# A change to a kernel

A Trainium2 kernel in raw Bass. Each change is traced through the code before it is run; then its result is given, and at the end why.

## The inputs

The reference program's inputs, by name, type and shape:

~~~text
L0_attn_x: float32 [4, 1024, 256]
L0_attn_W_theta: float32 [64, 256]
L0_attn_W_phi: float32 [64, 256]
L0_attn_W_g: float32 [256, 256]
L0_ffn_ln1_w: float32 [256]
L0_ffn_ln2_w: float32 [256]
L0_ffn_wqkv: float32 [384, 256]
L0_ffn_wo: float32 [256, 256]
L0_ffn_gate_w: float32 [8, 256]
L0_ffn_w13: float32 [8, 1024, 256]
L0_ffn_w2: float32 [8, 256, 512]
~~~

## The kernel

This version passes the check below. Parts that the changes do not touch are left out, as marked.

~~~python
# ... lines 1 to 3 stand in the diff
import concourse.bass as bass
from concourse import mybir
F32 = mybir.dt.float32
BF16 = mybir.dt.bfloat16
I32 = mybir.dt.int32
U32 = mybir.dt.uint32
ALU = mybir.AluOpType
ACT = mybir.ActivationFunctionType
AX = mybir.AxisListType
P = 128
NBATCH, SEQ, D = 4, 1024, 256
KD = D // P
TPB = SEQ // P
NTILE = NBATCH * TPB
LATENT = 64
NH, NKV, HD = 16, 4, 16
GRP = NH // NKV
QK = (NH + NKV) * HD
QKV = (NH + 2 * NKV) * HD
NE, TOPK, FFN = 8, 2, 512
KF = FFN // P
EPS = 1e-5
CH = 512
QR = SEQ // CH
# ... lines 28 to 30 left out
KPARTS = (3, 2, 1)
# ... lines 32 to 35 left out
NSTACK = 3
GROUPS = ((0,), (1,), (2,), (3,))
RW = D + 2
NOWHERE = 1 << 20
PAD_BLOCKS = 4
# ... lines 41 to 51 stand in the diff
NLEFT = max(LEFT) // P
assert all(n in (0, NLEFT * P) for n in LEFT)
MOST = 16
# ... lines 55 to 60 stand in the diff
        return [(jj, hh, 1, CH, (jj + 1) * P) for jj in range(TPR) for hh in range(GRP)]
    units = []
# ... lines 63 to 77 left out
HALF = TPB // 2
def gram_steps(b):
# ... lines 80 to 86 stand in the diff
    return [("scatter", gi, s, c) for s in range(TOPK) for c in range(len(GROUPS[gi]) * TPB)]
LATENCY, COLD, FIRST_ROWS = 0.05, 0.1, 4.0
DRAIN = {"PE": 0.15, "DVE": 0.08, "ACT": 0.11, "POOL": 0.04, "SP": 0.1}
# ... lines 90 to 105 left out
def work_of(step):
    stage, *at = step
    if stage == "gram":
        took = ("PE", 0.865 * TPB / gram_steps(at[0]))
# ... lines 110 to 118 left out
    if stage in ("score", "pv"):
        b, g, r, kt = at[:4]
        w = CH - max(kt * P - r * CH, 0)
        if stage == "score":
            n = heads_in(r, kt)[0]
            return ("PE", n * w / 2400 + 0.01), ("ACT", 0.06 + n * w / 1200)
# ... lines 125 to 133 stand in the diff
           "blockT", "up", "gatedT", "down")
WARM, WINDOW, WARM_TOOK, WARM_FROM = 0.8, 3.4, 0.22, 5.0
SPACING = 3.5
AHEAD = {"DVE": 1.7, "ACT": 1.9}
def plan():
    orders, steps, place = {e: [] for e in ENGINES}, [], {}
# ... lines 140 to 160 left out
        stage, b, i = step
        first = HALF // 2 if stage == "hT" else HALF
        return [(stage, b, i - 1)] if i == first else []
    def needs(step):
# ... lines 165 to 210 left out
        if stage in ("k_mm", "q1_mm", "q2_mm"):
# ... lines 212 to 281 left out
        if stage in ("rank", "wexp"):
# ... lines 283 to 307 left out
            return [scatter_steps(gi)[-1]] + [("blockT", b - NBLK), ("label", b - NBLK)] * (b >= NBLK)
# ... lines 309 to 312 left out
        if stage == "up":
            return [("blockT", b), ("fold", KD - 1, NE - 1), ("route", WORK[b][0], sum(route_steps(WORK[b][0])) - 1)] + gated_free(b) + (
                [("stage_even", b), ("stage_odd", b)] if b >= STAGED else [])
# ... lines 316 to 326 stand in the diff
        for i, step in enumerate(steps):
            yield first + (last - first) * i / max(len(steps) - 1, 1), step
    KTS = sum((r + 1) * TPR for r in range(QR))
    WHOLE = NKV * KTS
    def project(b):
        steps = [(0, ("load_x", b))]
        for half in range(2):
# ... lines 334 to 340 left out
        for half in range(2):
# ... lines 342 to 346 left out
    def close(b):
        steps = [("gate_h", b)] + [("xhat", b, j) for j in range(TPB)]
# ... lines 349 to 355 left out
    def sent(gi):
        steps = []
        for step in scatter_steps(gi):
# ... lines 359 to 373 left out
    def maxima():
        for n, (b, g) in enumerate(HEAD_GROUPS):
            steps = [s for r in range(QR) for s in [("max", b, g, r, u) for u in range(len(max_units(r)))] + [("maxT", b, g, r)]]
# ... lines 377 to 379 left out
    def stacks():
        for n, (b, g) in enumerate(HEAD_GROUPS):
            yield from spread_over((n - 1) * KTS - 6, (n - 1) * KTS, [("stack", b, g, c, qp) for c in range(QR) for qp in range(len(KPARTS))])
# ... lines 383 to 389 stand in the diff
    END = NBATCH * WHOLE
    streams = [(iter([(-1000.0, ("weights",))]), False), (iter([(-1000.0, ("pair",))]), False), (iter([(0.0, ("gate_wo",))]), False), (scores(), False), (((pv_at[s] + 1, s) for s in pvs), False), (masks(), False), (maxima(), False),
               (stacks(), False), (((pv_at["pv", *chunk_at(m), last_kt[m % QR]] + 2, ("pack", *chunk_at(m))) for m in range(NBATCH * NKV * QR)), False),
# ... lines 393 to 401 left out
    for stage in ("recip", "recip_store", "spread", "norm"):
        streams.append((iter([((b * KD + k + 1) * 2 * KTS + 3, (stage, b, k)) for b in range(NBATCH) for k in range(KD)]), False))
    for gi, g in enumerate(GROUPS):
        at = (g[-1] + 1) * WHOLE
# ... lines 406 to 415 left out
        at = (b + 1) * WHOLE
# ... lines 417 to 425 left out
        at = min(range(RING - n + 1), key=lambda i: max(empty[i:i + n]))
# ... lines 427 to 458 left out
        for engine in ENGINES:
# ... lines 460 to 499 left out
        for engine, pick in picks.items():
            if best is None or pick[1] < best[1][1]:
                best = engine, pick
        engine, (_, start, n, due, step, i) = best
# ... lines 504 to 537 left out
        if in_ring and engine in ("DVE", "ACT") and all(e not in ("DVE", "ACT") for e, _ in chain[i + 1:]):
# ... lines 539 to 545 left out
        self.engine, self.sem, self.passed = engine, sem, {}
    def wait_ge(self, name, n):
        if n > self.passed.get(name, 0):
            self.passed[name] = n
            self.engine.wait_ge(self.sem[name], n)
def slot(name, depth, m, parts=1):
    return f"{name}{m % depth}", 16 * parts * (m // depth + 1)
def mega_kernel(nc, x, wtheta, wphi, wgT, ln1, ln2, wqkvT, wo, woT, gateT, w13T, w2T,
                rope_q, rope_k, eye, tri, ids, out):
    with ExitStack() as ctx:
        orders, steps, place = plan()
        nth, last = {}, {}
        for step in steps:
            last[step[0]] = nth[step] = last.get(step[0], 0) + 1
        def sb(name, shape, dt=F32):
            return ctx.enter_context(nc.sbuf_tensor(name, shape, dt))[:]
        def carve(mem, sizes):
            at, views = 0, []
            for n in sizes:
                views.append(mem[:, at:at + n])
                at += n
            assert at <= mem.shape[1], (at, mem.shape)
            return views
        def grid(view, a):
            return view.rearrange("p (a b) -> p a b", a=a)
        w13_mem = sb("w13_mem", [P, KD * NE * 2 * FFN])
        w2_mem = sb("w2_mem", [P, NE * KF * D])
# ... lines 573 to 588 left out
        w13_s = w13_mem.rearrange("p (k n) -> p k n", k=KD)
        stack_n = (GRP + 1) * SEQ
        stack_mem = sb("stack_mem", [P, NSTACK * stack_n // 2])
        stack = [stack_mem.bitcast(BF16)[:, i * stack_n:(i + 1) * stack_n].rearrange("p (r h t) -> p r h t", r=QR, h=GRP + 1)
                 for i in range(NSTACK)]
        probs_mem = sb("probs_mem", [P, 2 * GRP * CH])
# ... lines 595 to 601 stand in the diff
        wo_s = sb("wo_s", [P, KD * (NE + D)]).rearrange("p (k n) -> p k n", k=KD)
        wo_in = attnT[:, 0, 0:KD * D].rearrange("p (k n) -> p k n", k=KD)
# ... lines 604 to 606 left out
        ident = sb("ident", [P, P])
# ... lines 608 to 610 left out
        before = sb("before", [P, P], BF16)
# ... lines 612 to 624 left out
        iota = sb("iota", [P, 32])
        iota128 = sb("iota128", [P, MOST + 1])
# ... lines 627 to 634 stand in the diff
        iota_left = sb("iota_left", [P, NLEFT])
        left_of = sb("left_of", [P, LAST * 3 * NE]).rearrange("p (g a e) -> p g a e", g=LAST, a=3)
        wt_f, wp_f = sets[1][0:LATENT, 0:D], sets[1][0:LATENT, D:2 * D]
        blocks = [sb(f"block{i}", [P, RW]) for i in range(NBLK)]
        blockT = [grid(sb(f"blockT{i}", [P, KD * P]), KD) for i in range(2)]
        gated = [sb(f"gated{i}", [P, FFN]) for i in range(2)]
        gatedT = [sb(f"gatedT{i}", [P, FFN]) for i in range(2)]
        def gated_of(w):
            return gated[w % 2] if w < STAGED else (gated + gatedT)[w % NGATED]
# ... lines 644 to 651 stand in the diff
        assert max(NB) * (NE - 1) <= 4 * n8
        routing = [carve(route_mem, route_sizes)] * len(GROUPS)
# ... lines 654 to 674 left out
        turn, free = {}, {}
        for step in steps:
# ... lines 677 to 686 left out
        rows = [nc.dram_tensor(f"routed{i}", [n * P + (LEFT + [0])[i + 1], RW], F32, kind="Internal").ap() for i, n in enumerate(NB)]
# ... lines 688 to 690 left out
        out_rows = out.rearrange("b n d -> (b n) d")
# ... lines 692 to 695 left out
        names = ["load_eye", "load_latent", "load_wg", "load_wqkv", "load_rope", "load_tri", "load_ids", "load_ln2", "load_wo", "load_gate",
                 "x_half0", "x_half1", "x1_store", "x1_load", "set", "ids", "carry_load", *[f"stack{i}_{c}" for i in range(NSTACK) for c in range(QR)],
                 "pair_mm", "xnT_mm", "gram_mm", "square_mm", "x1_mm", "hT_mm", "v_mm", "k_mm", "q1_mm", "q2_mm", "max_mm", "maxT_mm",
                 "score_mm", "pv_mm", "wo_mm", "gate_wo_mm", "rank_mm", "blockT_mm", "up_mm", "gatedT_mm", "down_mm",
                 "pair_out", "xnT_out", "gram_out", "square_out", "hT_out", "v_out", "split_hi", "split_mid", "exp", "pv_out", "gate_wo", "gate_h",
# ... lines 701 to 707 stand in the diff
        sem = {n: ctx.enter_context(nc.semaphore(n)) for n in names}
        def buffer_loaded(q, b, g, r):
            n = b * NKV + g
            for c in range(r + 1):
                q.wait_ge(f"stack{n % NSTACK}_{c}", 16 * 2 * len(KPARTS) * (n // NSTACK + 1))
# ... lines 713 to 729 left out
        def routed(gi, part):
            n = sum(sum(route_steps(i)) for i in range(gi))
            first, second, third = route_steps(gi)
# ... lines 733 to 735 left out
        def _(e):
            q = Queue(e, sem)
            def load_x(b):
                for i in range(2):
                    half = slice(i * TPB // 2, (i + 1) * TPB // 2)
# ... lines 741 to 768 left out
            for step in orders["SP"]:
# ... lines 770 to 811 left out
                elif stage == "pack":
                    b, g, r = at
                    m = chunk(b, g, r)
                    k, row = divmod(g * GRP * HD, P)
# ... lines 816 to 848 left out
                elif stage == "fill":
                    i, = at
                    m = nth[step] - 1
                    to = rows[LAST].rearrange("(n p) c -> p n c", p=P)[:, i * PAD_BLOCKS:min((i + 1) * PAD_BLOCKS, NB[LAST])]
# ... lines 853 to 865 left out
                elif stage == "w2":
# ... lines 867 to 869 left out
                    q.wait_ge(*slot("w2_load", 4, m - 4))
                    e.dma_start(w2_mem[:, ex * KF * D:(ex + 1) * KF * D].rearrange("p (k n) -> p k n", k=KF),
                                w2T[:, ex, :].rearrange("(k p) n -> p k n", p=P)).then_inc(sem[f"w2_load{m % 4}"], 16)
                elif stage == "fetch":
# ... lines 874 to 878 left out
                    if w >= NBLK:
# ... lines 880 to 886 stand in the diff
            q = Queue(e, sem)
            made = 0
            def setting():
                nonlocal made
                q.wait_ge("set", made)
                made += 1
            setting()
            e.memset(pad, 0.0).then_inc(sem["set"], 1)
            setting()
            e.memset(pad.bitcast(I32)[:, D:D + 1], NOWHERE).then_inc(sem["set"], 1)
            setting()
            e.memset(v1[:, :, :, :, HD:HD + 1], 1.0).then_inc(sem["set"], 1)
            for s in stack:
                setting()
                e.memset(s[STACK:STACK + NMAX, :, GRP, :], 1.0).then_inc(sem["set"], 1)
            setting()
            q.wait_ge("load_ids", 16)
            e.tensor_copy(hrow.bitcast(I32)[:, :, D], ids_s[:, 0:TPB]).then_inc(sem["set"], 1)
            setting()
            e.iota(iota, pattern=[[1, 32]], base=0, channel_multiplier=0, allow_small_or_imprecise_dtypes=True).then_inc(sem["set"], 1)
            setting()
            e.iota(iota128, pattern=[[P, MOST + 1]], base=0, channel_multiplier=0, allow_small_or_imprecise_dtypes=True).then_inc(sem["set"], 1)
            setting()
            e.memset(onesf, 1.0).then_inc(sem["set"], 1)
            setting()
# ... lines 912 to 917 stand in the diff
            e.memset(resets.rearrange("p (e t) -> p e t", e=NE)[:, :, 0:1], 0.0).then_inc(sem["set"], 1)
            for step in orders["POOL"]:
# ... lines 920 to 942 left out
                                    channel_multiplier=-1).then_inc(sem["mask"], 1)
# ... lines 944 to 951 left out
                    e.tensor_tensor(x1_late[:, j], x1_late[:, j], hrow[:, j, 0:D], ALU.add).then_inc(sem["base"], 1)
# ... lines 953 to 956 left out
                elif stage == "scatter":
# ... lines 958 to 971 left out
                    e.indirect_dma_start(rows[gi], bass.IndirectOffsetOnAxis(ap=places(gi)[0][s].bitcast(I32)[:, c:c + 1], axis=0),
                                         source, None).then_inc(sem[f"scatter{m % 6}"], 16)
# ... lines 974 to 992 stand in the diff
            for step in orders["ACT"]:
                stage, *at = step
                if stage == "pair":
                    q.wait_ge("pair_mm", 1)
                    e.activation(pairT, grid(turn[step][0], KD), ACT.Copy, scale=float(D) ** -0.5).then_inc(sem["pair_out"], 1)
# ... lines 998 to 1036 left out
                    e.activation(attnT.bitcast(BF16)[:, 0, j * D:(j + 1) * D], hrow[:, j, 0:D], ACT.Square, accum_out=sumsq[:, j:j + 1]).then_inc(sem["square_sum"], 1)
# ... lines 1038 to 1096 left out
                elif stage == "up" and at[1] == 0:
                    w, _ = at
                    q.wait_ge("up_mm", nth[step])
                    if w < STAGED:
                        q.wait_ge("gatedT_mm", w - 1)
                    elif w - NGATED >= STAGED:
                        q.wait_ge("down_mm", w - NGATED + 1)
                    else:
                        q.wait_ge("gatedT_mm" if w % NGATED < 2 else "down_mm", STAGED - (w % 2 == STAGED % 2))
# ... lines 1106 to 1124 stand in the diff
            made = {}
            def in_chain(name):
                q.wait_ge(name, made.get(name, 0))
                made[name] = made.get(name, 0) + 1
# ... lines 1129 to 1189 left out
            def route(gi):
                batches = GROUPS[gi]
                nt, nb = len(batches) * TPB, NB[gi]
                e1, e2, pos, tot, run_, wts, wk, small, jm, lpos, blk = routing[gi]
                lg = logits[:, gi % 2 * TPB:gi % 2 * TPB + nt]
                e1v, e2v, posv, totv, runv = (v.rearrange("p (e t) -> p t e", e=NE) for v in (e1, e2, pos, tot, run_))
# ... lines 1196 to 1202 left out
                def by_expert(v):
                    return v.unsqueeze(1).broadcast_to([P, nt, NE])
# ... lines 1205 to 1238 left out
                e.tensor_scalar(w2c, d, 1.0, 2.0, ALU.add, ALU.mult).then_inc(sem[n], 1)
# ... lines 1240 to 1245 left out
                yield
                q.wait_ge("rank_out", 2 * (gi + 1))
# ... lines 1248 to 1254 stand in the diff
                in_chain(n)
                e.tensor_tensor(run_, run_, tot, ALU.subtract).then_inc(sem[n], 1)
                yield
                in_chain(n)
                e.tensor_tensor(pos, pos, run_, ALU.add).then_inc(sem[n], 1)
                yield
                if gi:
                    old_first, old_end, old_n = (left_of[:, gi - 1, a] for a in range(3))
                    in_chain(n)
                    e.tensor_tensor(cnt, cnt, old_n, ALU.add).then_inc(sem[n], 1)
                    yield
# ... lines 1266 to 1276 stand in the diff
                yield
                in_chain(n)
                e.tensor_tensor_scan(endb, onesf[:, 0:NE], nblk, 0.0, ALU.mult, ALU.add).then_inc(sem[n], 1)
                yield
                in_chain(n)
                e.tensor_tensor(startb, endb, nblk, ALU.subtract).then_inc(sem[n], 1)
                yield
                if gi == LAST:
                    in_chain(n)
# ... lines 1286 to 1292 stand in the diff
                    in_chain(n)
                    e.tensor_scalar(taken, startb, -1.0, float(NB[gi]), ALU.mult, ALU.add).then_inc(sem[n], 1)
                    yield
                    in_chain(n)
                    e.scalar_tensor_tensor(taken, taken, 0.0, nblk, ALU.max, ALU.min).then_inc(sem[n], 1)
                    yield
                    in_chain(n)
                    e.tensor_scalar(taken, taken, float(P), None, ALU.mult).then_inc(sem[n], 1)
# ... lines 1301 to 1305 left out
                    e.tensor_tensor(number, cnt, taken, ALU.subtract).then_inc(sem[n], 1)
                    yield
                    in_chain(n)
                    e.tensor_tensor_scan(end, onesf[:, 0:NE], number, 0.0, ALU.mult, ALU.add).then_inc(sem[n], 1)
                    yield
                    in_chain(n)
                    e.tensor_tensor(first, end, number, ALU.subtract).then_inc(sem[n], 1)
                    yield
# ... lines 1314 to 1334 stand in the diff
                in_chain(n)
                e.tensor_tensor(e2, e2, pos, ALU.mult).then_inc(sem[n], 1)
                yield
                in_chain(n)
                e.tensor_reduce(q1, e1v, AX.X, ALU.add).then_inc(sem[n], 1)
                yield
                in_chain(n)
                e.tensor_reduce(q2, e2v, AX.X, ALU.add).then_inc(sem[n], 1)
# ... lines 1343 to 1349 left out
                if gi:
                    def of_left(v):
                        return v.unsqueeze(1).broadcast_to([P, NLEFT, NE])
                    m1, m2, m3 = (grid(v[:, 0:NLEFT * NE], NLEFT) for v in (e1, e2, tot))
                    rows_i = iota_left.unsqueeze(2).broadcast_to([P, NLEFT, NE])
# ... lines 1355 to 1358 left out
                    e.tensor_tensor(m2, rows_i, of_left(old_end), ALU.is_ge).then_inc(sem[n], 1)
                    yield
                    in_chain(n)
                    e.tensor_tensor(step_of, begin, old_first, ALU.subtract).then_inc(sem[n], 1)
                    yield
                    in_chain(n)
                    e.tensor_tensor(m1, m1, m2, ALU.subtract).then_inc(sem[n], 1)
                    yield
# ... lines 1367 to 1391 stand in the diff
                    yield
                    in_chain(n)
                    e.tensor_tensor(moved, moved, iota_left, ALU.add).then_inc(sem[n], 1)
                    yield
# ... lines 1396 to 1401 stand in the diff
                                ).then_inc(sem[n], 1)
                yield
                in_chain(n)
                e.tensor_reduce(acc, ended, AX.X, ALU.add).then_inc(sem[n], 1)
                yield
# ... lines 1407 to 1412 stand in the diff
                    chains[make, key] = make(*key)
                next(chains[make, key])
            for step in orders["DVE"]:
                stage, *at = step
                if stage == "prepare":
                    q.wait_ge("load_eye", 16)
                    e.tensor_copy(identb, ident).then_inc(sem["const"], 1)
# ... lines 1420 to 1444 left out
                elif stage == "x1":
                    b, i = at
                    to = x1[b % 2][:, 2 * i:2 * i + 2]
# ... lines 1448 to 1462 left out
                elif stage == "k_mm":
                    b, c = at
                    cols, n, bk = slice(c * CH, (c + 1) * CH), split_unit(b, c, 0), turn[step][0]
# ... lines 1466 to 1472 left out
                elif stage == "q2_mm":
                    b, c = at
                    cols, n = slice(c * CH, (c + 1) * CH), split_unit(b, c, 0)
                    first, second = turn["q1_mm", b, c][0], turn[step][0]
# ... lines 1477 to 1524 left out
                elif stage == "wo":
                    b, j = at
                    t = b * TPB + j
                    row = hgate[:, j, 0:NE + D]
# ... lines 1529 to 1552 left out
                elif stage == "rank":
                    gi, = at
                    bk, n8 = turn[step][0], len(GROUPS[gi]) * TPB * NE
# ... lines 1556 to 1570 left out
                    e.tensor_copy(blockT[w % 2], grid(turn[step][0][:, 0:KD * P], KD)).then_inc(sem["blockT_out"], 1)
                elif stage == "up":
                    w, half = at
                    if half == 0:
                        q.wait_ge("tanh", w + 1)
                        q.wait_ge("up_mm", nth[step])
                        e.scalar_tensor_tensor(gated_of(w), gated_of(w), 1.0, turn[step][0], ALU.add, ALU.mult).then_inc(sem["gated"], 1)
                    else:
                        q.wait_ge("up_mm", nth[step])
                        q.wait_ge("gated", 2 * w + 1)
                        e.tensor_tensor(gated_of(w), turn[step][0], gated_of(w), ALU.mult).then_inc(sem["gated"], 1)
# ... lines 1582 to 1588 stand in the diff
                    w, = at
                    gi, c = WORK[w]
# ... lines 1591 to 1600 stand in the diff
            offset = {}
            for step in orders["PE"]:
                stage, *at = step
                if step in turn:
                    bk, emptied_at = turn[step]
# ... lines 1606 to 1623 left out
                elif stage == "gram":
                    b, i = at
                    to = gram_parts(b)
# ... lines 1627 to 1630 left out
                elif stage == "square":
                    b, second = at
# ... lines 1633 to 1685 left out
                elif stage == "max":
# ... lines 1687 to 1693 left out
                    for c in range(nh):
# ... lines 1695 to 1697 left out
                        to = bk[:, CH:CH + w] if r else bk[:, c * pitch:c * pitch + w]
# ... lines 1699 to 1752 left out
                elif stage == "up":
                    w, half = at
                    gi, c = WORK[w]
                    q.wait_ge("blockT_out", w + 1)
# ... lines 1757 to 1788 stand in the diff
def rope_tables():
    inv_freq = (np.float32(1.0) / np.power(np.float32(THETA), np.arange(0, HD, 2, dtype=np.float32) / np.float32(HD))).astype(np.float32)
# ... lines 1791 to 1821 left out
~~~

## The check

Each version is built for the chip and then run in the instruction-level simulator with its race detector on. The run must end, and the outputs must be finite and agree with the reference within bounds. A version can fail by a data race, a semaphore race, a deadlock, NaN or inf, wrong values, a read of memory that it has not written, or a refusal by the build. The simulator fills memory that was never written with NaN and refuses most reads of bytes that still belong to an earlier tile. The race detector takes semaphore waits and drains, with what follows from them, as order. Queue order serves between TensorE's matmuls and transposes, except in the row-tile case below; on another engine it does not order a compute instruction's write after an earlier compute instruction's read, whatever the distance. It also counts as data races, when nothing orders them, two engines on one PSUM bank and 32-partition quadrant, reads included; two matmuls from different row tiles of one tiling mode into one bank and quadrant; and two Pool instructions in which different Q7 cores both read or both write the same 16 partitions, the cores being counted from each operand's start partition. A wait on an engine's compute instruction covers its earlier compute instructions. Most reads of SBUF or PSUM bytes last written under another tensor's name are refused, padding included.

## Change 1, to the kernel above

~~~diff
--- before.py
+++ after.py
@@ -1,3 +1,4 @@
+import itertools
 from collections import deque
 from contextlib import ExitStack
 import numpy as np
@@ -41,11 +42,12 @@
 NBLK, NYOUT, NLABEL = 4, 3, 8
 NSLOT, NGATED = 4, 4
 LAST = len(GROUPS) - 1
+HB = P // 2
 def split_rows():
     blocks, left = [], [0]
     for gi, g in enumerate(GROUPS):
         n = left[-1] + TOPK * len(g) * SEQ
-        blocks.append((n + NE * (P - 1)) // P if gi == LAST else -(-(n - NE * (P - 1)) // P))
+        blocks.append(-(-((n + NE * (HB - 1)) // HB) // 2) if gi == LAST else -(-(n - NE * (P - 1)) // P))
         left.append(n - blocks[-1] * P)
     return blocks, left[:-1]
 NB, LEFT = split_rows()
@@ -55,6 +57,10 @@
 assert all(LEFT[gi] + len(g) * SEQ <= MOST * P for gi, g in enumerate(GROUPS))
 WORK = [(gi, c) for gi in range(len(GROUPS)) for c in range(NB[gi])]
 STAGED = sum(NB[:2])
+HALVES = (LEFT[LAST] + TOPK * len(GROUPS[LAST]) * SEQ + NE * (HB - 1)) // HB
+SURE = -(-(LEFT[LAST] + TOPK * len(GROUPS[LAST]) * SEQ - NE * HB) // P)
+MIXED = len(WORK) - NB[LAST] + SURE
+NHALF = 2 * (NB[LAST] - SURE)
 HEAD_GROUPS = [(b, g) for b in range(NBATCH) for g in range(NKV)]
 def max_units(r):
     if r:
@@ -80,7 +86,7 @@
     return KD if b else TPB
 PROJECT_DUE = ((-900, -800), (-2, 24), (8, 36), (20, 48))
 def route_steps(gi):
-    return 14, 3 + 1 + 3 + 2 * (gi > 0) + 4 + (2 if gi == LAST else 13) + 6 + (0 if not gi else 8 if gi == LAST else 14), 3
+    return 14, 3 + 1 + 3 + 2 * (gi > 0) + 4 + (12 if gi == LAST else 13) + 6 + 14 * (gi > 0), 3 + 7 * (gi == LAST)
 def scatter_steps(gi):
     return new_rows(gi) + [("scatter", gi, TOPK, c) for c in range(NLEFT * (gi > 0))]
 def new_rows(gi):
@@ -125,9 +131,20 @@
         last = kt == KEYS[r][-1]
         return (("PE", 0.23 + w / 600), ("ACT", 0.49)) if last else (("PE", 0.23 + w / 600),)
     if stage == "up":
-        took = 1.72 if at[0] < STAGED else 1.82
+        took = 1.72 if at[0] < STAGED else 1.82 if at[0] < MIXED else 1.87
         return (("PE", took), ("DVE", 0.6)) if at[1] else (("PE", took), ("ACT", 0.49), ("DVE", 0.6))
+    if stage in ("stage_even", "stage_odd", "down") and at[0] >= MIXED:
+        return {"stage_even": (("ACT", 2.9),), "stage_odd": (("DVE", 2.05),), "down": (("PE", 1.85), ("DVE", 0.4), ("POOL", 3.6))}[stage]
     return WORK_OF[stage]
+def weights_at(w):
+    return (w - STAGED,) if w < MIXED else (MIXED - STAGED + 2 * (w - MIXED), MIXED - STAGED + 2 * (w - MIXED) + 1)
+def weights_before(w):
+    at = weights_at(w)[-1] - NSLOT
+    return [v for v in range(STAGED, w) if at in weights_at(v)]
+def adds(n):
+    return n + max(n - MIXED, 0) - (n == len(WORK) and HALVES % 2)
+def staged(w):
+    return w - STAGED + 1 if w < MIXED else MIXED - STAGED + 3 * (w - MIXED + 1)
 ENGINES = ("PE", "DVE", "ACT", "POOL", "SP")
 RING = 7
 IN_RING = ("pair", "xnT", "gram", "square", "x1", "hT", "v", "k_mm", "q1_mm", "q2_mm", "max", "maxT", "score", "wo", "gate_wo", "rank",
@@ -316,11 +333,11 @@
         if stage in ("stage_even", "stage_odd"):
             gi = WORK[b][0]
             return [("fold", KD - 1, NE - 1), ("route", gi, sum(route_steps(gi)) - 1)] + through(NBATCH - 1, NKV - 1) + [pvs[-1]] + (
-                [("up", b - NSLOT, 1)] if b - NSLOT >= STAGED else [])
+                [("up", w, 1) for w in weights_before(b)]) + ([("w2", NE - 1)] + [("down", b - 2)] * (b - 2 >= MIXED) if b >= MIXED else [])
         if stage == "gatedT":
             return [("up", b, 1)] + [("down", b - 2)] * (b > 1)
         if stage == "down":
-            return [("gatedT", b) if b < STAGED else ("up", b, 1), ("label", b), ("w2", NE - 1)] + [("base_store", GROUPS[WORK[b][0]][-1], TPB - 1)]
+            return [("gatedT", b) if b < STAGED or b >= MIXED else ("up", b, 1), ("label", b), ("w2", NE - 1)] + [("base_store", GROUPS[WORK[b][0]][-1], TPB - 1)]
         return []
     FILLS = [("fill", i) for i in range(-(-NB[LAST] // PAD_BLOCKS))]
     def spread_over(first, last, steps):
@@ -383,7 +400,7 @@
     def experts():
         n, steps = len(WORK), [("blockT", 0)]
         for w in range(n + 1):
-            steps += [("up", w, 0)] * (w < n) + [("gatedT", w - 1)] * (0 < w <= STAGED) + [("blockT", w + 1)] * (w + 1 < n)
+            steps += [("up", w, 0)] * (w < n) + [("gatedT", w - 1)] * (0 < w <= STAGED or w > MIXED) + [("blockT", w + 1)] * (w + 1 < n)
             steps += [("up", w, 1)] * (w < n) + [("down", w - 1)] * (w > 0)
         return [(LATER + i, s) for i, s in enumerate(steps)]
     LATER = 1e5
@@ -595,7 +612,8 @@
         probs = [p.rearrange("p (h q) -> p h q", h=GRP) for p in (probs_mem[:, 0:GRP * CH], probs_mem[:, GRP * CH:])]
         hgate = sb("hrow", [P, TPB * (NE + RW)]).rearrange("p (t c) -> p t c", t=TPB)
         hrow = hgate[:, :, NE:]
-        attnT = sb("attnT", [P, KD * SEQ]).rearrange("p (k t) -> p k t", k=KD)
+        attnT_mem = sb("attnT", [P, KD * SEQ])
+        attnT = attnT_mem.rearrange("p (k t) -> p k t", k=KD)
         heads_out = [sb("heads_out0", [P, CH]), sb("heads_out1", [P, CH])]
         recip_rows = sb("recip_rows", [P, SEQ])
         sums = sb("sums", [P, 2 * GRP * SEQ // P])
@@ -627,8 +645,9 @@
         onesf = sb("onesf", [P, NE])
         falling = sb("falling", [P, NE])
         resets = sb("resets", [P, NE * TPB])
-        bexp_mem = sb("bexp", [1, sum(NB)], I32)
-        bexp = [bexp_mem[:, sum(NB[:i]):sum(NB[:i + 1])] for i in range(len(GROUPS))]
+        bexp_mem = sb("bexp", [1, MIXED + NHALF], I32)
+        bexp = [bexp_mem[:, sum(NB[:i]):min(sum(NB[:i + 1]), MIXED)] for i in range(len(GROUPS))]
+        bexp_half = bexp_mem[:, MIXED:]
         tri_in = recip_rows[:, 0:2 * P]
         left_rows = sb("left_rows", [P, NLEFT * RW]).rearrange("p (t c) -> p t c", t=NLEFT)
         pad = left_rows[:, 0]
@@ -644,8 +663,13 @@
         youts = [sb(f"yout{i}", [P, D]) for i in range(NYOUT)]
         slots = [grid(m[:, i * KD * 2 * FFN:(i + 1) * KD * 2 * FFN], KD) for m in (probs_mem, stack_mem) for i in range(2)]
         assert len(slots) == NSLOT
+        behind = carve(stack_mem[:, 2 * KD * 2 * FFN:], [KF * D] * 3)
+        *mixedT, heads_left = carve(attnT_mem, [FFN, FFN, KF * D])
+        w2_slots = behind + [heads_left]
         labels = sb("labels", [P, NLABEL * 2])
         labels = [labels[:, 2 * i:2 * i + 2] for i in range(NLABEL)]
+        elsewhere = sb("elsewhere", [P, 2], I32)
+        second_rows = sb("second_rows", [P, NHALF // 2], I32)
         n8 = TPB * NE
         route_sizes = [n8, n8, n8, n8, n8, 4 * TPB, 2 * TPB, 11 * NE, MOST * NE, NLEFT + 1, max(NB) + 1]
         route_mem = sb("route_mem", [P, sum(route_sizes)])
@@ -701,7 +725,7 @@
                  "weight_exp", "tanh", "gatedT_out", "stage_even", "stage_odd", "xhat", "w13", "gate_w", "square_sum",
                  "const", "wqkv", "stats", "aggr", "norm1", "xn", "x1", "stats2", "aggr2", "norm2", "h", "rope", "split_sum", "split_res", "split_lo",
                  "max", "neg", "recip", "norm", "x2", "norm3", "h2", "logits", "route", "rank_out", "weight",
-                 "blockT_out", "gated", "y", "label", "mask", "base", "add_out"]
+                 "blockT_out", "gated", "y", "label", "second", "mask", "base", "add_out"]
         for name, depth in (("split_store", 4), ("max_load", 2), ("recips_store", 2), ("spread", 2), ("pack", 2),
                             ("base_store", 4), ("w13_load", 4), ("w2_load", 4), ("block_load", 6), ("pad_store", 2), ("scatter", 6)):
             names += [f"{name}{i}" for i in range(depth)]
@@ -880,7 +904,7 @@
                         q.wait_ge("blockT_mm", w - NBLK + 1)
                         q.wait_ge("label", w - NBLK + 1)
                     e.dma_start(blocks[w % NBLK], rows[gi][c * P:(c + 1) * P, :]).then_inc(sem[f"block_load{w % 6}"], 16)
-            q.wait_ge("add_out", 16 * len(WORK))
+            q.wait_ge("add_out", 16 * adds(len(WORK)))
             landed(q, "base_store", 4, NTILE)
         @block.gpsimd
         def _(e):
@@ -912,6 +936,9 @@
             e.iota(iota_left, pattern=[[P, NLEFT]], base=0, channel_multiplier=1, allow_small_or_imprecise_dtypes=True).then_inc(sem["set"], 1)
             setting()
             e.iota(falling, pattern=[[-1, NE]], base=NE, channel_multiplier=0, allow_small_or_imprecise_dtypes=True).then_inc(sem["set"], 1)
+            for i, side in enumerate((ALU.is_lt, ALU.is_ge)):
+                setting()
+                e.tensor_scalar(elsewhere[:, i:i + 1], iota_left[:, 0:1], float(HB), float(NOWHERE), side, ALU.mult).then_inc(sem["set"], 1)
             setting()
             e.memset(resets, 1.0).then_inc(sem["set"], 1)
             setting()
@@ -974,19 +1001,31 @@
                 elif stage == "label":
                     w, = at
                     q.wait_ge(*slot("block_load", 6, w))
-                    q.wait_ge("add_out", 16 * (w - NLABEL + 1))
+                    q.wait_ge("add_out", 16 * adds(w - NLABEL + 1))
                     q.wait_ge("y", w - NLABEL + 1)
-                    e.tensor_copy(labels[w % NLABEL].bitcast(I32), blocks[w % NBLK].bitcast(I32)[:, D:D + 2]).then_inc(sem["label"], 1)
+                    if w >= MIXED and adds(w + 1) - adds(w) > 1:
+                        q.wait_ge("set", 16)
+                        row = labels[w % NLABEL].bitcast(I32)[:, 0:1]
+                        q.wait_ge("second", 2 * (w - MIXED))
+                        e.tensor_copy(labels[w % NLABEL].bitcast(I32), blocks[w % NBLK].bitcast(I32)[:, D:D + 2]).then_inc(sem["second"], 1)
+                        q.wait_ge("second", 2 * (w - MIXED) + 1)
+                        e.tensor_tensor(second_rows[:, w - MIXED:w - MIXED + 1], row, elsewhere[:, 0:1], ALU.add).then_inc(sem["second"], 1)
+                        q.wait_ge("second", 2 * (w - MIXED) + 2)
+                        e.tensor_tensor(row, row, elsewhere[:, 1:2], ALU.add).then_inc(sem["label"], 1)
+                    else:
+                        e.tensor_copy(labels[w % NLABEL].bitcast(I32), blocks[w % NBLK].bitcast(I32)[:, D:D + 2]).then_inc(sem["label"], 1)
                 elif stage == "down":
                     w, = at
                     gi, _ = WORK[w]
                     q.wait_ge("label", w + 1)
-                    q.wait_ge("add_out", 16 * w)
                     q.wait_ge("y", w + 1)
                     landed(q, "base_store", 4, (GROUPS[gi][-1] + 1) * TPB)
-                    e.indirect_dma_start(out_rows, bass.IndirectOffsetOnAxis(ap=labels[w % NLABEL].bitcast(I32)[:, 0:1], axis=0), youts[w % NYOUT], None,
-                                         bounds_check=NBATCH * SEQ - 1, oob_is_err=False, compute_op=ALU.add).then_inc(sem["add_out"], 16)
-            q.wait_ge("add_out", 16 * len(WORK))
+                    for i in range(adds(w + 1) - adds(w)):
+                        to = second_rows[:, w - MIXED:w - MIXED + 1] if i else labels[w % NLABEL].bitcast(I32)[:, 0:1]
+                        q.wait_ge("add_out", 16 * (adds(w) + i))
+                        e.indirect_dma_start(out_rows, bass.IndirectOffsetOnAxis(ap=to, axis=0), youts[w % NYOUT], None,
+                                             bounds_check=NBATCH * SEQ - 1, oob_is_err=False, compute_op=ALU.add).then_inc(sem["add_out"], 16)
+            q.wait_ge("add_out", 16 * adds(len(WORK)))
         @block.scalar
         def _(e):
             q = Queue(e, sem)
@@ -1106,19 +1145,31 @@
                     e.activation(gated_of(w), turn[step][0], ACT.Tanh, scale=0.5).then_inc(sem["tanh"], 1)
                 elif stage == "gatedT":
                     w, = at
-                    q.wait_ge("gatedT_mm", w + 1)
+                    q.wait_ge("gatedT_mm", nth[step])
                     q.wait_ge("down_mm", w - 1)
-                    e.activation(gatedT[w % 2], turn[step][0], ACT.Copy).then_inc(sem["gatedT_out"], 1)
+                    if w >= MIXED:
+                        q.wait_ge("square_sum", NTILE)
+                    e.activation(gatedT[w % 2] if w < STAGED else mixedT[w % 2], turn[step][0], ACT.Copy).then_inc(sem["gatedT_out"], 1)
                 elif stage == "stage_even":
                     w, = at
                     gi, c = WORK[w]
                     q.wait_ge("w13", KD * NE)
                     q.wait_ge("route", routed(gi, "all"))
                     attention_done(q)
-                    if w - NSLOT >= STAGED:
-                        q.wait_ge("up_mm", 2 * (w - NSLOT + 1))
-                    at_w = e.value_load(bexp[gi][0:1, c:c + 1], min_val=0, max_val=(NE - 1) * 2 * FFN)
-                    e.activation(slots[w % NSLOT][:, 0], w13_s[:, 0, bass.ds(at_w, 2 * FFN)], ACT.Copy).then_inc(sem["stage_even"], 1)
+                    for v in weights_before(w):
+                        q.wait_ge("up_mm", 2 * (v + 1))
+                    if w >= MIXED:
+                        for i in range(4):
+                            q.wait_ge(f"w2_load{i}", 16 * (NE // 4))
+                        q.wait_ge("square_sum", NTILE)
+                        if w - 2 >= MIXED:
+                            q.wait_ge("down_mm", w - 1)
+                    for i, n in enumerate(weights_at(w)):
+                        of = bexp[gi][0:1, c:c + 1] if w < MIXED else bexp_half[0:1, 2 * (w - MIXED) + i:2 * (w - MIXED) + i + 1]
+                        at_w = e.value_load(of, min_val=0, max_val=(NE - 1) * 2 * FFN)
+                        e.activation(slots[n % NSLOT][:, 0], w13_s[:, 0, bass.ds(at_w, 2 * FFN)], ACT.Copy).then_inc(sem["stage_even"], 1)
+                        if w >= MIXED and i == 0:
+                            e.activation(w2_slots[2 * (w % 2) + i], w2_mem[:, bass.ds(at_w, KF * D)], ACT.Copy).then_inc(sem["stage_even"], 1)
         @block.vector
         def _(e):
             q = Queue(e, sem)
@@ -1248,7 +1299,7 @@
                 in_chain(n)
                 e.tensor_tensor_scan(run_, resets, tot, 0.0, ALU.mult, ALU.add).then_inc(sem[n], 1)
                 yield
-                cnt, nblk, endb, startb, taken, begin, more, step_of, m3_from, _, _ = (small[:, a * NE:(a + 1) * NE] for a in range(11))
+                cnt, nblk, endb, startb, taken, begin, more, step_of, m3_from, half, halves = (small[:, a * NE:(a + 1) * NE] for a in range(11))
                 in_chain(n)
                 e.tensor_copy(cnt, runv[:, nt - 1]).then_inc(sem[n], 1)
                 yield
@@ -1266,11 +1317,13 @@
                     in_chain(n)
                     e.tensor_tensor(posv, posv, by_expert(old_n), ALU.add).then_inc(sem[n], 1)
                     yield
-                bounds, beyond = (iota128[:, 0:MOST], ALU.is_gt) if gi == LAST else (iota128[:, 1:MOST + 1], ALU.is_ge)
-                jmv = jm.rearrange("p (e j) -> p e j", e=NE)
-                in_chain(n)
-                e.tensor_tensor(jmv, cnt.unsqueeze(2).broadcast_to([P, NE, MOST]), bounds.unsqueeze(1).broadcast_to([P, NE, MOST]), beyond
-                                ).then_inc(sem[n], 1)
+                jmv, counts = jm.rearrange("p (e j) -> p e j", e=NE), cnt.unsqueeze(2).broadcast_to([P, NE, MOST])
+                in_chain(n)
+                if gi == LAST:
+                    e.scalar_tensor_tensor(jmv, counts, -float(HB), iota128[:, 0:MOST].unsqueeze(1).broadcast_to([P, NE, MOST]), ALU.add, ALU.is_gt
+                                           ).then_inc(sem[n], 1)
+                else:
+                    e.tensor_tensor(jmv, counts, iota128[:, 1:MOST + 1].unsqueeze(1).broadcast_to([P, NE, MOST]), ALU.is_ge).then_inc(sem[n], 1)
                 yield
                 in_chain(n)
                 e.tensor_reduce(nblk, jmv, AX.X, ALU.add).then_inc(sem[n], 1)
@@ -1286,7 +1339,22 @@
                     e.tensor_scalar(begin, startb, float(P), None, ALU.mult).then_inc(sem[n], 1)
                     yield
                     in_chain(n)
-                    e.tensor_tensor(posv, posv, by_expert(begin), ALU.add).then_inc(sem[n], 1)
+                    e.tensor_scalar(taken, nblk, float(P), None, ALU.mult).then_inc(sem[n], 1)
+                    yield
+                    in_chain(n)
+                    e.tensor_tensor(half, cnt, taken, ALU.is_gt).then_inc(sem[n], 1)
+                    yield
+                    in_chain(n)
+                    e.tensor_tensor_scan(halves, onesf[:, 0:NE], half, 0.0, ALU.mult, ALU.add).then_inc(sem[n], 1)
+                    yield
+                    in_chain(n)
+                    e.tensor_tensor(half, halves, half, ALU.subtract).then_inc(sem[n], 1)
+                    yield
+                    in_chain(n)
+                    e.scalar_tensor_tensor(more, half, float(HB), taken, ALU.mult, ALU.subtract).then_inc(sem[n], 1)
+                    yield
+                    in_chain(n)
+                    e.scalar_tensor_tensor(more, endb[:, NE - 1:NE].broadcast_to([P, NE]), float(P), more, ALU.mult, ALU.add).then_inc(sem[n], 1)
                     yield
                 else:
                     first, end, number = (left_of[:, gi, a] for a in range(3))
@@ -1314,21 +1382,21 @@
                     in_chain(n)
                     e.scalar_tensor_tensor(more, first, float(NB[gi] * P), taken, ALU.add, ALU.subtract).then_inc(sem[n], 1)
                     yield
-                    in_chain(n)
-                    e.tensor_tensor(totv, posv, by_expert(taken), ALU.is_ge).then_inc(sem[n], 1)
-                    yield
-                    in_chain(n)
-                    e.tensor_tensor(more, more, begin, ALU.subtract).then_inc(sem[n], 1)
-                    yield
-                    in_chain(n)
-                    e.tensor_tensor(totv, totv, by_expert(more), ALU.mult).then_inc(sem[n], 1)
-                    yield
-                    in_chain(n)
-                    e.tensor_tensor(posv, posv, by_expert(begin), ALU.add).then_inc(sem[n], 1)
-                    yield
-                    in_chain(n)
-                    e.tensor_tensor(pos, pos, tot, ALU.add).then_inc(sem[n], 1)
-                    yield
+                in_chain(n)
+                e.tensor_tensor(totv, posv, by_expert(taken), ALU.is_ge).then_inc(sem[n], 1)
+                yield
+                in_chain(n)
+                e.tensor_tensor(more, more, begin, ALU.subtract).then_inc(sem[n], 1)
+                yield
+                in_chain(n)
+                e.tensor_tensor(totv, totv, by_expert(more), ALU.mult).then_inc(sem[n], 1)
+                yield
+                in_chain(n)
+                e.tensor_tensor(posv, posv, by_expert(begin), ALU.add).then_inc(sem[n], 1)
+                yield
+                in_chain(n)
+                e.tensor_tensor(pos, pos, tot, ALU.add).then_inc(sem[n], 1)
+                yield
                 in_chain(n)
                 e.tensor_tensor(e1, e1, pos, ALU.mult).then_inc(sem[n], 1)
                 yield
@@ -1367,25 +1435,24 @@
                     in_chain(n)
                     e.tensor_tensor(m1, m1, of_left(step_of), ALU.mult).then_inc(sem[n], 1)
                     yield
-                    if gi != LAST:
-                        in_chain(n)
-                        e.tensor_tensor(m3_from, taken, old_n, ALU.min).then_inc(sem[n], 1)
-                        yield
-                        in_chain(n)
-                        e.tensor_tensor(m3_from, m3_from, old_first, ALU.add).then_inc(sem[n], 1)
-                        yield
-                        in_chain(n)
-                        e.tensor_tensor(m3, rows_i, of_left(m3_from), ALU.is_ge).then_inc(sem[n], 1)
-                        yield
-                        in_chain(n)
-                        e.tensor_tensor(m3, m3, m2, ALU.subtract).then_inc(sem[n], 1)
-                        yield
-                        in_chain(n)
-                        e.tensor_tensor(m3, m3, of_left(more), ALU.mult).then_inc(sem[n], 1)
-                        yield
-                        in_chain(n)
-                        e.tensor_tensor(m1, m1, m3, ALU.add).then_inc(sem[n], 1)
-                        yield
+                    in_chain(n)
+                    e.tensor_tensor(m3_from, taken, old_n, ALU.min).then_inc(sem[n], 1)
+                    yield
+                    in_chain(n)
+                    e.tensor_tensor(m3_from, m3_from, old_first, ALU.add).then_inc(sem[n], 1)
+                    yield
+                    in_chain(n)
+                    e.tensor_tensor(m3, rows_i, of_left(m3_from), ALU.is_ge).then_inc(sem[n], 1)
+                    yield
+                    in_chain(n)
+                    e.tensor_tensor(m3, m3, m2, ALU.subtract).then_inc(sem[n], 1)
+                    yield
+                    in_chain(n)
+                    e.tensor_tensor(m3, m3, of_left(more), ALU.mult).then_inc(sem[n], 1)
+                    yield
+                    in_chain(n)
+                    e.tensor_tensor(m1, m1, m3, ALU.add).then_inc(sem[n], 1)
+                    yield
                     moved = jm[:, 0:NLEFT]
                     in_chain(n)
                     e.tensor_reduce(moved, m1, AX.X, ALU.add).then_inc(sem[n], 1)
@@ -1396,6 +1463,7 @@
                     in_chain(n)
                     e.tensor_copy(lpos[:, 0:NLEFT].bitcast(I32), moved).then_inc(sem[n], 1)
                     yield
+                nb = SURE if gi == LAST else nb
                 acc, ended = blk[0:1, 0:nb], grid(route_mem[0:1, 0:nb * (NE - 1)], nb)
                 in_chain(n)
                 e.tensor_tensor(ended, iota[0:1, 0:nb].unsqueeze(2).broadcast_to([1, nb, NE - 1]), endb[0:1, 0:NE - 1].unsqueeze(1).broadcast_to([1, nb, NE - 1]), ALU.is_ge
@@ -1407,6 +1475,31 @@
                 in_chain(n)
                 e.tensor_scalar(bexp[gi], acc, float(2 * FFN), None, ALU.mult).then_inc(sem[n], 1)
                 yield
+                if gi == LAST:
+                    ends, past = jm[0:1, 0:2 * NE - 1], jm[0:1, 2 * NE:2 * NE + NHALF]
+                    acc, ended = blk[0:1, 0:NHALF], grid(route_mem[0:1, 0:NHALF * (2 * NE - 1)], NHALF)
+                    in_chain(n)
+                    e.tensor_scalar(ends[:, 0:NE], endb[0:1], 2.0, -2.0 * SURE, ALU.mult, ALU.add).then_inc(sem[n], 1)
+                    yield
+                    in_chain(n)
+                    e.tensor_scalar(past, iota[0:1, 0:NHALF], ends[:, NE - 1:NE], -float(NE), ALU.is_ge, ALU.mult).then_inc(sem[n], 1)
+                    yield
+                    in_chain(n)
+                    e.tensor_scalar(ends[:, NE:], halves[0:1, 0:NE - 1], ends[:, NE - 1:NE], None, ALU.add).then_inc(sem[n], 1)
+                    yield
+                    in_chain(n)
+                    e.tensor_tensor(ended, iota[0:1, 0:NHALF].unsqueeze(2).broadcast_to([1, NHALF, 2 * NE - 1]), ends.unsqueeze(1).broadcast_to([1, NHALF, 2 * NE - 1]),
+                                    ALU.is_ge).then_inc(sem[n], 1)
+                    yield
+                    in_chain(n)
+                    e.tensor_reduce(acc, ended, AX.X, ALU.add).then_inc(sem[n], 1)
+                    yield
+                    in_chain(n)
+                    e.tensor_tensor(acc, acc, past, ALU.add).then_inc(sem[n], 1)
+                    yield
+                    in_chain(n)
+                    e.tensor_scalar(bexp_half, acc, float(2 * FFN), None, ALU.mult).then_inc(sem[n], 1)
+                    yield
             chains = {}
             def go_on(make, *key):
                 if (make, key) not in chains:
@@ -1582,7 +1675,7 @@
                 elif stage == "down":
                     w, = at
                     q.wait_ge("down_mm", w + 1)
-                    q.wait_ge("add_out", 16 * (w - NYOUT + 1))
+                    q.wait_ge("add_out", 16 * adds(w - NYOUT + 1))
                     q.wait_ge("label", w + 1)
                     e.tensor_scalar(youts[w % NYOUT], turn[step][0][:, 0:D], labels[w % NLABEL][:, 1:2], None, ALU.mult).then_inc(sem["y"], 1)
                 elif stage == "stage_odd":
@@ -1591,10 +1684,20 @@
                     q.wait_ge("w13", KD * NE)
                     q.wait_ge("route", routed(gi, "all"))
                     attention_done(q)
-                    if w - NSLOT >= STAGED:
-                        q.wait_ge("up_mm", 2 * (w - NSLOT + 1))
-                    at_w = e.value_load(bexp[gi][0:1, c:c + 1], min_val=0, max_val=(NE - 1) * 2 * FFN)
-                    e.tensor_copy(slots[w % NSLOT][:, 1], w13_s[:, 1, bass.ds(at_w, 2 * FFN)]).then_inc(sem["stage_odd"], 1)
+                    for v in weights_before(w):
+                        q.wait_ge("up_mm", 2 * (v + 1))
+                    if w >= MIXED:
+                        for i in range(4):
+                            q.wait_ge(f"w2_load{i}", 16 * (NE // 4))
+                        q.wait_ge("square_sum", NTILE)
+                        if w - 2 >= MIXED:
+                            q.wait_ge("down_mm", w - 1)
+                    for i, n in enumerate(weights_at(w)):
+                        of = bexp[gi][0:1, c:c + 1] if w < MIXED else bexp_half[0:1, 2 * (w - MIXED) + i:2 * (w - MIXED) + i + 1]
+                        at_w = e.value_load(of, min_val=0, max_val=(NE - 1) * 2 * FFN)
+                        e.tensor_copy(slots[n % NSLOT][:, 1], w13_s[:, 1, bass.ds(at_w, 2 * FFN)]).then_inc(sem["stage_odd"], 1)
+                        if w >= MIXED and i == 1:
+                            e.tensor_copy(w2_slots[2 * (w % 2) + i], w2_mem[:, bass.ds(at_w, KF * D)]).then_inc(sem["stage_odd"], 1)
         @block.tensor
         def _(e):
             q = Queue(e, sem)
@@ -1757,32 +1860,42 @@
                     if half == 0:
                         q.wait_ge("route", routed(gi, "all"))
                         q.wait_ge("w13", KD * NE)
+                    if half == 0 and w < MIXED:
                         offset[w] = e.value_load(bexp[gi][0:1, c:c + 1], min_val=0, max_val=(NE - 1) * 2 * FFN)
                     if w < STAGED:
                         for k in range(KD):
                             m = e.matmul(bk, blockT[w % 2][:, k], w13_s[:, k, bass.ds(offset[w] + half * FFN, FFN)],
                                          start=(k == 0), stop=(k == KD - 1))
                     else:
-                        q.wait_ge("stage_even", w - STAGED + 1)
-                        q.wait_ge("stage_odd", w - STAGED + 1)
+                        q.wait_ge("stage_even", staged(w))
+                        q.wait_ge("stage_odd", staged(w))
+                    if w >= MIXED:
+                        for k in range(KD):
+                            for i, n in enumerate(weights_at(w)):
+                                m = e.matmul(bk[i * HB:(i + 1) * HB], blockT[w % 2][:, k, i * HB:(i + 1) * HB], slots[n % NSLOT][:, k, half * FFN:(half + 1) * FFN],
+                                             start=(k == 0), stop=(k == KD - 1))
+                    elif w >= STAGED:
                         for c in range(KF):
                             for k in range(KD):
-                                m = e.matmul(bk[:, c * P:(c + 1) * P], slots[w % NSLOT][:, k, half * FFN + c * P:half * FFN + (c + 1) * P], blockT[w % 2][:, k],
+                                m = e.matmul(bk[:, c * P:(c + 1) * P], slots[weights_at(w)[0] % NSLOT][:, k, half * FFN + c * P:half * FFN + (c + 1) * P], blockT[w % 2][:, k],
                                              start=(k == 0), stop=(k == KD - 1))
                     m.then_inc(sem["up_mm"], 1)
                 elif stage == "gatedT":
                     w, = at
                     q.wait_ge("gated", 2 * (w + 1))
                     for k in range(KF):
-                        m = e.transpose(bk[:, k * P:(k + 1) * P], gated[w % 2][:, k * P:(k + 1) * P], ident)
+                        m = e.transpose(bk[:, k * P:(k + 1) * P], gated_of(w)[:, k * P:(k + 1) * P], ident)
                     m.then_inc(sem["gatedT_mm"], 1)
                 elif stage == "down":
                     w, = at
-                    q.wait_ge(*(("gatedT_out", w + 1) if w < STAGED else ("gated", 2 * (w + 1))))
-                    rowsT = gatedT[w % 2] if w < STAGED else gated_of(w)
+                    q.wait_ge(*(("gated", 2 * (w + 1)) if STAGED <= w < MIXED else ("gatedT_out", nth["gatedT", w])))
+                    rowsT = gatedT[w % 2] if w < STAGED else gated_of(w) if w < MIXED else mixedT[w % 2]
                     for i in range(4):
                         q.wait_ge(f"w2_load{i}", 16 * (NE // 4))
-                    for k in range(KF):
+                    for k, i in itertools.product(range(KF), range(2)) if w >= MIXED else ():
+                        m = e.matmul(bk[i * HB:(i + 1) * HB, 0:D], rowsT[:, k * P + i * HB:k * P + (i + 1) * HB], w2_slots[2 * (w % 2) + i][:, k * D:(k + 1) * D],
+                                     start=(k == 0), stop=(k == KF - 1))
+                    for k in range(KF) if w < MIXED else ():
                         m = e.matmul(bk[:, 0:D], rowsT[:, k * P:(k + 1) * P], w2_mem[:, bass.ds(offset[w] + k * D, D)],
                                      start=(k == 0), stop=(k == KF - 1))
                     m.then_inc(sem["down_mm"], 1)
~~~

### Trace

1. Hunks in order.
   - `itertools` import.
   - `HB`, new `NB[LAST]`; `HALVES`, `SURE`, `MIXED`, `NHALF`; `route_steps`.
   - Timing, plus `weights_at`, `weights_before`, `adds`, `staged`.
   - Needs for stage and `down`; order in `experts`.
   - `attnT_mem`, split `bexp_mem`/`bexp_half`, `w2_slots`, `mixedT`, `elsewhere`, `second_rows`, semaphore `second`.
   - Pool: two more "set" instructions, split labels, up to two scatter-adds per block.
   - ACT/DVE: staging of two w13 slots and w2 copies; `gatedT` into `mixedT`.
   - DVE `route`: half blocks.
   - PE: half-partition matmuls in `up` and `down`.

2. Constants. Groups 0 to 2: ceil(1032/128)=9, leaving 896; ceil(1928/128)=16, leaving 896; again 16 and 896. Last: n=2944, (2944+504)//64=53, so `HALVES`=53 and NB=27. `WORK` has 68 entries, `STAGED`=25, `SURE`=2432/128=19, `MIXED`=60, `NHALF`=16. Is 19 always whole? `nblk` counts j with cnt-64 > 128j, hence nblk >= (cnt-64)/128; the sum is at least 19. The rest per expert is at most 64 rows. Total halves are the sum of ceil(cnt/64), at most 53 of 54. cnt is at most 1920, inside `MOST`*P=2048. Closed.

3. Yields of `route` for gi=3. The branch has begin, taken, half, halves, half, more, more = 7, then five shared: 12. The left part is 8+6=14. The third part is 3+7=10. All match `route_steps`, so the generator never ends early and `routed` agrees. For gi 1 and 2 the five moved steps are still within 13, and 14 is unchanged.

4. Positions. `more` = 64*halves_before - taken, plus 128*endb[7], minus begin. A row with pos >= taken gets pos + begin + more = 128*endb[7] + 64*halves_before + pos - taken, which is right. Left rows: m3 covers old_first+min(taken, old_n) up to old_end and adds the same `more`. m3 lies in `tot`, whose use by `posv` is over by the chain.

5. Expert of a half. `ends[0:8]` = 2*endb-38, `ends[8:15]` = ends[7]+halves[0:7]. For h below ends[7] the count is the expert; above it, 8+count-8. The maximum is 7, inside `max_val`=7168. `ended` is 16*15=240 columns, within the 256 of the first four n8 arrays, below `small`, `jm`, `blk`. `ends` takes jm 0..14 and `past` 16..31. `acc` takes 16 of 28. `moved` in jm was already copied to `lpos` in the chain. The pointer scalar ends[:, 7:8] is [1,1] fp32, legal. `bexp[3]` is 41..60, 19 columns, equal to the new nb.

6. Does "set" reach 16? pad 1, 2; v1 3; stacks 6; ids 7; iota 8; iota128 9; onesf 10; iota_left 11; falling 12; elsewhere 13, 14; resets 15, 16. Yes. Could a left-out consumer wait on 14 for `resets`? Such lines are left out. Batch masks come later on Pool, and the attention results on which routing depends pass through them, which covers earlier Pool work. No failure is shown.

7. Labels. Column 0 of `elsewhere` is 2^20 for p<64, column 1 for p>=64. w=60: second waits 0, 1, 2, copy, second row, then row with the label increment; w=61 starts at 2; w=66 ends at 14. The Pool integer add of int32 inputs and output is exact. Each Pool read follows a wait on its writer. A padding label 2^20 or 2^21 is out of bounds and skipped.

8. Are destinations unique within a DMA? A token may be in both halves under two experts, and the Trainium skill's DMA page says repeated indices lose additions. Two DMAs separate the halves, with `add_out` waits at 16*(adds(w)+i). adds(67)=74 and adds(68)=75: block 67 issues one, and its second half is the never-filled 54th. Final wait 1200 equals 75*16. `youts` waits adds(w-2), covering block w-3; labels wait adds(w-7), covering w-8. Closed.

9. w13 slots. w=59 uses n=34; w=60 uses 35, 36; w=61 uses 37, 38; w=67 uses 49, 50. `weights_before(60)`: 32, giving v=57, wait up_mm 116, which also covers n=31 of v=56. w=61: v=59. w=62: 36, giving v=60. For w below 29 the list is empty. Increments: per mixed block ACT does slot, w2, slot = 3; DVE slot, slot, w2 = 3. staged(59)=35, staged(60)=38, staged(67)=59. Correct.

10. w2 slots. `behind` starts at 4096 of 7680, taking 3072 of 3584. `attnT_mem` is 2048 = 512+512+1024. Who used those bytes? Stack reads end at `attention_done`; attnT holds attention outputs and the ACT Square scratch. ACT and DVE wait `square_sum` 32, and the last square takes hrow, which follows the wo products from attnT. Reuse waits down_mm >= w-1, i.e. down(w-2). mixedT has the same wait. Names stay the same tensor. w2 offset ex*1024 equals KF*D*ex, and the copy ends at most at 8192. All four w2_load waits precede.

11. PE `up` mixed: outputs at partitions 0-63 and 64-127 of one bank, M=64, K=128, N=512. Does start of one clear the other? The Trainium skill's PSUM page gives the zero region as bank x quadrants written; 0,1 and 2,3 are disjoint. Both use all rows, so no two row tiles clash. Output starts 0 and 64 are legal column positions. lhsT blockT[:, k, 64 columns] gives rows x FFN. The result is untransposed, then four transposes into mixedT, then `down` with K=128, N=256 and the same halves. Increments sit on the last matmul.

12. Deadlock? Order at 61: up(61,0), gatedT(60), blockT(62), up(61,1), down(60); then up(62,0) with stage(62) needing down(60), already issued. gatedT(60) follows up(60,1). nth for gatedT(60) is 26, and gatedT_mm, gatedT_out waits use nth. At 68: gatedT(67), down(67). How the left-out ring code names the count that frees a gatedT bank cannot be seen; w+1 there would hang. No printed line shows that.

13. gated buffers: gated_of(w) for w>=29 waits down_mm w-3, later than the transpose of w-4. y reads the bank after down_mm w+1. Fill covers all 27 blocks, so no padding row is unwritten. Space growth: about 8+32 bytes, and bexp is 76 int32 wide; small. One more semaphore.

14. Weighing: every printed count, slot and range agrees. The riskiest new access is the DVE copy into `heads_left` over attnT, closed by `q.wait_ge("square_sum", NTILE)` and later by `down_mm`. Remaining risk lies in the left-out bank-freeing lines and left-out "set" waits. A pass is forecast.

Verdict before the run: it passes the check (chance of passing: 80 in 100).

### Result

The version passed the check.

## Why change 1 passed

A near version failed with a data race:

~~~text
RaceCondition: Serialization hazard (Pool instruction with Q7 core 4 reading SBUF partitions 64-79 then Pool instruction with Q7 core 0 reading SBUF partitions 64-79): the earlier instruction completes at semaphore $198 >= 880 and engine Pool has only waited for $198 >= 864 when the current instruction issues; two Q7 cores both reading, or both writing, the same 16 SBUF partitions at the same time can corrupt data and hang the Pool engine (seen on trn2 hardware). Make the Pool engine wait for the earlier instruction's completion before it issues the current one.
Earlier instruction:
[cut]
~~~

From that version to this one (the hunks that bear on the fault; one other is left out):

~~~diff
--- before.py
+++ after.py
@@ -936,6 +937,7 @@
             setting()
             e.iota(falling, pattern=[[-1, NE]], base=NE, channel_multiplier=0, allow_small_or_imprecise_dtypes=True).then_inc(sem["set"], 1)
-            setting()
-            e.memset(second_rows, NOWHERE).then_inc(sem["set"], 1)
+            for i, side in enumerate((ALU.is_lt, ALU.is_ge)):
+                setting()
+                e.tensor_scalar(elsewhere[:, i:i + 1], iota_left[:, 0:1], float(HB), float(NOWHERE), side, ALU.mult).then_inc(sem["set"], 1)
             setting()
             e.memset(resets, 1.0).then_inc(sem["set"], 1)
@@ -1003,9 +1005,12 @@
                     q.wait_ge("y", w - NLABEL + 1)
                     if w >= MIXED and adds(w + 1) - adds(w) > 1:
-                        q.wait_ge("set", 15)
-                        e.tensor_copy(second_rows[HB:P, w - MIXED:w - MIXED + 1], blocks[w % NBLK].bitcast(I32)[HB:P, D:D + 1]).then_inc(sem["second"], 1)
-                        e.tensor_copy(labels[w % NLABEL].bitcast(I32)[0:HB], blocks[w % NBLK].bitcast(I32)[0:HB, D:D + 2]).then_inc(sem["second"], 1)
-                        e.tensor_copy(labels[w % NLABEL][HB:P, 1:2], blocks[w % NBLK][HB:P, D + 1:D + 2]).then_inc(sem["second"], 1)
-                        e.memset(labels[w % NLABEL].bitcast(I32)[HB:P, 0:1], NOWHERE).then_inc(sem["label"], 1)
+                        q.wait_ge("set", 16)
+                        row = labels[w % NLABEL].bitcast(I32)[:, 0:1]
+                        q.wait_ge("second", 2 * (w - MIXED))
+                        e.tensor_copy(labels[w % NLABEL].bitcast(I32), blocks[w % NBLK].bitcast(I32)[:, D:D + 2]).then_inc(sem["second"], 1)
+                        q.wait_ge("second", 2 * (w - MIXED) + 1)
+                        e.tensor_tensor(second_rows[:, w - MIXED:w - MIXED + 1], row, elsewhere[:, 0:1], ALU.add).then_inc(sem["second"], 1)
+                        q.wait_ge("second", 2 * (w - MIXED) + 2)
+                        e.tensor_tensor(row, row, elsewhere[:, 1:2], ALU.add).then_inc(sem["label"], 1)
                     else:
                         e.tensor_copy(labels[w % NLABEL].bitcast(I32), blocks[w % NBLK].bitcast(I32)[:, D:D + 2]).then_inc(sem["label"], 1)
~~~

The riskiest place is the Pool label split. From block 60 to 66 the labels need separate destinations for partitions 0-63 and 64-127.

The near version got them by slicing operands: `second_rows[HB:P, ...]` was copied from `blocks[w % NBLK].bitcast(I32)[HB:P, D:D + 1]`. By the check, Q7 cores are counted from each operand's start partition, so core 0 reads partitions 64-79 there. In an operand starting at 0, core 4 reads them. Nothing showed the earlier instruction to be finished: it completes at 880, and Pool had waited only for 864.

The message's pair is cut. The earlier instruction is likely the block 54 scatter-add reading its label column, since 16 * 55 = 880 on `add_out`. The later one is likely the sliced copy.

This version's label split never slices partitions. `elsewhere` is built once with `ALU.is_lt` and `ALU.is_ge`. Then `e.tensor_tensor(second_rows[:, w - MIXED:w - MIXED + 1], row, elsewhere[:, 0:1], ALU.add)` and the in-place add push the unwanted half out of bounds. All these operands start at partition 0, so each core keeps its 16 partitions whichever scatter-add is in flight. The `second` waits order the copy and both adds. The rule against two cores on the same 16 partitions is in the message; the counting from the start partition is in the check.

The trace in hindsight. The forecast was right. Step 7 came nearest: it followed the `second` waits and the full-height masks. It never asked whether a Pool operand starts away from partition 0, so the near version's hazard was not tested, and step 14 named the copy into `heads_left` as the riskiest access instead. Steps 8 and 9 recount correctly: 75 scatter-adds give 1200, and `staged(67)` is 59.

Steps 6, 10 and 12 leaned on left-out lines: other waits on `set`, the readers behind `attention_done`, and the count that frees a `gatedT` bank. The pass settles those for the simulator only; no chip run is shown.

To carry over. When a change splits a Pool operation by partition halves, check each operand's start partition against other Pool instructions still in flight on those partitions, scatter-adds with their index column likely included. Full-height operands with a mask keep every Q7 core on its own partitions.
